# A change to a kernel

A Trainium2 kernel in Tile. Each change is traced through the code before it is run; then its result is given, and at the end why.

## The inputs

The reference program's inputs, by name, type and shape:

~~~text
x: float32 [128, 128, 256]
adj: float32 [128, 128, 128]
L0_gnn_w_se: float32 [3, 256]
L0_gnn_b_se: float32 [3]
L0_gnn_conv1_w: float32 [256, 256, 1]
L0_gnn_bn1_g: float32 [256]
L0_gnn_bn1_b: float32 [256]
L0_gnn_bn1_m: float32 [256]
L0_gnn_bn1_v: float32 [256]
L0_gnn_conv2_w: float32 [256, 256, 17]
L0_gnn_bn2_g: float32 [256]
L0_gnn_bn2_b: float32 [256]
L0_gnn_bn2_m: float32 [256]
L0_gnn_bn2_v: float32 [256]
L0_gnn_w_msg: float32 [256, 256]
L0_gnn_b_msg: float32 [256]
L0_gnn_w_ih: float32 [768, 512]
L0_gnn_b_ih: float32 [768]
L0_gnn_w_hh: float32 [768, 256]
L0_gnn_b_hh: float32 [768]
L1_gnn_W1: float32 [5, 256, 512]
L1_gnn_b1: float32 [5, 512]
L1_gnn_W2: float32 [5, 512, 256]
L1_gnn_b2: float32 [5, 256]
L1_gnn_fusion_w: float32 [5]
~~~

## The kernel

This version passes the check below.

~~~python
from contextlib import ExitStack
import concourse.bass as bass
import concourse.tile as tile
from concourse import mybir
from concourse.masks import make_identity
from concourse._compat import with_exitstack
F32 = mybir.dt.float32
AF = mybir.ActivationFunctionType
ALU = mybir.AluOpType
AX = mybir.AxisListType
P = 128
EPS = 1e-5
KW = 17
PAD = 8
BB = 4
HG = 64
OUTW = 64
LW = 80
NP_ = LW // 2
WCH = 64
NR = 2 * LW - P
PARTS = [32, 32, 32, 16, 16]
NN = 25
HID = 512
GROUPS = [
    (25, [(0, 25)]),
    (9, [(0, 9)]),
    (7, [(0, 1), (9, 6)]),
    (6, [(6, 3), (12, 3)]),
    (6, [(3, 3), (9, 3)]),
]
def _packs(size, s):
    k = -(-size * s // (P // s * s))
    b = [j * size // k for j in range(k + 1)]
    return [(b[j], b[j + 1] - b[j]) for j in range(k)]
def _chunks(size):
    out = []
    for g, (s, _) in enumerate(GROUPS):
        n = 513
        for b0, nb in _packs(size, s):
            if n + nb * s > 512:
                out.append((g, []))
                n = 0
            out[-1][1].append((b0, nb))
            n += nb * s
    return out
V_BN1, V_BN2, V_IH, V_HH, V_B1, V_B2 = 0, 8, 16, 22, 28, 48
NV = 58
STOP = object()
@with_exitstack
def gnn_kernel(ctx: ExitStack, tc: tile.TileContext, io, out: bass.AP):
    nc = tc.nc
    x, adjT = io["x"], io["adjT"]
    B, N, D = x.shape
    C = D // P
    NBLK = B // BB
    T = BB * N
    NBH = HG // BB
    NH = B // HG
    cst = ctx.enter_context(tc.tile_pool(name="cst", bufs=1))
    dram = ctx.enter_context(tc.tile_pool(name="dram", bufs=1, space=bass.MemoryType.DRAM))
    psum = ctx.enter_context(tc.tile_pool(name="psum", bufs=8, space=bass.MemoryType.PSUM))
    def bank():
        return psum.tile([P, 512], F32, tag="bank", name="bank")
    def row(name, n):
        return bass.AP(tensor=io[name].tensor, offset=io[name].offset, ap=[[0, P], [1, n]])
    gt = cst.tile([P, LW], F32)
    nc.sync.dma_start(gt, io["gt"])
    vec = cst.tile([P, NV], F32)
    nc.sync.dma_start(vec, io["vec"])
    wse3 = cst.tile([P, C, 3], F32)
    nc.sync.dma_start(wse3, io["wse"].rearrange("(c p) o -> p c o", p=P))
    bse = cst.tile([67, 1], F32)
    nc.gpsimd.memset(bse, 0.0)
    for r in (0, 32, 64):
        nc.sync.dma_start(bse[r:r + 3, :], io["bse"])
    fd = cst.tile([P, 2 * LW], F32)
    nc.sync.dma_start(fd, io["fd"])
    idm = cst.tile([P, N], F32)
    nc.sync.dma_start(idm, io["idm"])
    wc1 = cst.tile([P, C, D], F32)
    nc.sync.dma_start(wc1, io["wc1"].rearrange("(c p) o -> p c o", p=P))
    ident = cst.tile([P, P], F32)
    make_identity(nc, ident)
    mhalf = cst.tile([P, BB], F32)
    nc.gpsimd.memset(mhalf, -0.5)
    bn = cst.tile([P, 2, 2, C], F32)
    for j, v0 in enumerate((V_BN1, V_BN2)):
        g, b, m, v = (vec[:, v0 + 2 * q:v0 + 2 * q + 2] for q in range(4))
        sc, sh = bn[:, j, 0, :], bn[:, j, 1, :]
        ve = cst.tile([P, C], F32, name=f"bnve{j}")
        nc.vector.tensor_scalar(ve, v, EPS, None, op0=ALU.add)
        rs = cst.tile([P, C], F32, name=f"bnrs{j}")
        nc.gpsimd.tensor_tensor(rs, ve, mhalf[:, :C], op=ALU.pow)
        nc.vector.tensor_mul(sc, g, rs)
        nc.vector.tensor_mul(ve, m, sc)
        nc.vector.tensor_sub(sh, b, ve)
    sc2, sh2 = bn[:, 1, 0, :], bn[:, 1, 1, :]
    bnb = cst.tile([P, 2 * C, P], F32)
    nc.vector.tensor_copy(bnb, bn[:, 0].rearrange("p q c -> p (q c)")[:, :, None].to_broadcast([P, 2 * C, P]))
    psb = bank()
    for q in range(2 * C):
        nc.tensor.matmul(psb[:, q * P:(q + 1) * P], bnb[:, q, :], ident, start=True, stop=True)
    bnr = cst.tile([P, 2, D], F32)
    nc.scalar.copy(bnr.rearrange("p q d -> p (q d)"), psb)
    sh1 = bnr[:, 1, :]
    nc.vector.tensor_mul(wc1, wc1, bnr[:, 0:1, :].to_broadcast([P, C, D]))
    brz = cst.tile([P, 4], F32)
    nc.vector.tensor_add(brz, vec[:, V_IH:V_IH + 4], vec[:, V_HH:V_HH + 4])
    wms = cst.tile([P, C, D], F32)
    bms = cst.tile([P, D], F32)
    wih = cst.tile([P, 2 * C, 3 * D], F32)
    whh = cst.tile([P, C, 3 * D], F32)
    fw = cst.tile([P, 5], F32)
    def layernorm(wk, dst, src, n):
        st = wk.tile([P, BB, 6], F32, tag="st", name="st", bufs=2)
        mv = wk.tile([P, BB, 2], F32, tag="mv", name="mv", bufs=2)
        for b in range(BB):
            nc.vector.bn_stats(st[:n, b, :], src[:n, b, :])
            nc.vector.bn_aggr(mv[:n, b, :], st[:n, b, :])
        ve = wk.tile([P, BB], F32, tag="ve", name="ve", bufs=2)
        nc.vector.tensor_scalar(ve[:n], mv[:n, :, 1], EPS, None, op0=ALU.add)
        rs = wk.tile([P, BB], F32, tag="rs", name="rs", bufs=2)
        nc.gpsimd.tensor_tensor(rs[:n], ve[:n], mhalf[:n, :BB], op=ALU.pow)
        for b in range(BB):
            nc.vector.tensor_scalar(dst[:n, b, :], src[:n, b, :], mv[:n, b, 0:1], rs[:n, b:b + 1],
                                    op0=ALU.subtract, op1=ALU.mult)
    htd = [dram.tile([P, C, T], F32, tag=f"ht{i}", name=f"htd{i}") for i in range(NBLK)]
    vd = dram.tile([C, D // WCH, P, LW, WCH], F32, tag="vd", name="vd")
    yd = [dram.tile([HG, 2, LW, D], F32, tag=f"yd{h}", name=f"yd{h}") for h in range(NH)]
    def weight_spectra(pool, c, q):
        w2 = pool.tile([P, WCH // 4, P], F32, tag="w2", name="w2", bufs=2)
        nc.sync.dma_start(w2, io["w2t"][:, c, q])
        sp = pool.tile([P, LW, WCH], F32, tag="sp", name="sp", bufs=2)
        for t in range(WCH // 16):
            ps = [bank() for _ in range(4)]
            for j in range(4):
                for r in range(4):
                    nc.tensor.matmul(ps[r][:, j * LW:(j + 1) * LW], w2[32 * r:32 * r + KW, 4 * t + j, :],
                                     gt[32 * r:32 * r + KW, :], start=True, stop=True)
            for r in range(4):
                o0 = t * 16 + 4 * r
                dst, s = sp[:, :, o0:o0 + 4], ps[r][:, :4 * LW].rearrange("p (j d) -> p d j", j=4)
                if r % 2:
                    nc.vector.tensor_copy(dst, s)
                else:
                    nc.scalar.copy(dst, s)
            yield
        nc.sync.dma_start(vd[c, q], sp)
    def head(wk, X, i):
        xt = wk.tile([P, BB, D], F32, tag="xt", name="xt", bufs=2)
        nc.sync.dma_start(xt, x[i * BB:(i + 1) * BB].rearrange("b n d -> n b d"))
        ln = wk.tile([P, BB, D], F32, tag="ln", name="ln", bufs=2)
        layernorm(wk, ln, xt, P)
        ht = wk.tile([P, C, T], F32, tag="ht", name="ht", bufs=2)
        for c in range(C):
            ps = bank()
            for b in range(BB):
                nc.tensor.transpose(ps[:, b * N:(b + 1) * N], ln[:, b, c * P:(c + 1) * P], ident)
            nc.scalar.activation(ht[:, c, :], ps, AF.Relu)
        nc.scalar.dma_start(htd[i], ht)
        h1 = wk.tile([P, BB, D], F32, tag="h1", name="h1", bufs=2)
        for h in range(BB // 2):
            ps = bank()
            pv = ps.rearrange("p (b d) -> p b d", b=2)
            for bb in range(2):
                b = 2 * h + bb
                for c in range(C):
                    nc.tensor.matmul(pv[:, bb, :], ht[:, c, b * N:(b + 1) * N], wc1[:, c, :],
                                     start=c == 0, stop=c == C - 1)
            hv = h1[:, 2 * h:2 * h + 2, :]
            nc.vector.tensor_tensor(hv, pv, sh1[:, None, :].to_broadcast([P, 2, D]), op=ALU.add)
            nc.scalar.activation(hv, hv, AF.Relu)
        yield
        g0 = (i * BB) % HG
        for c in range(C):
            xv = X[:, c].rearrange("p a k (w g) -> p (a k) w g", w=2)
            for h in range(BB // 2):
                ps = bank()
                for bb in range(2):
                    nc.tensor.matmul(ps[:, bb * 2 * LW:(bb + 1) * 2 * LW], h1[:, 2 * h + bb, c * P:(c + 1) * P], fd,
                                     start=True, stop=True)
                s = ps[:, :4 * LW].rearrange("p (g w d) -> p d w g", g=2, w=2)
                dst = xv[:, :, :, g0 + 2 * h:g0 + 2 * h + 2]
                for w in range(2):
                    if h:
                        nc.vector.tensor_copy(dst[:, :, w], s[:, :, w])
                    else:
                        nc.scalar.copy(dst[:, :, w], s[:, :, w])
        yield
    def heads(wk, X, h, between=None):
        todo = None
        for i in range(h * NBH, (h + 1) * NBH):
            nxt = head(wk, X, i)
            next(nxt)
            if between:
                between()
            if todo:
                next(todo)
            todo = nxt
        next(todo)
    def spectral(bp, X, h):
        for p0 in range(0, NP_, 4):
            ys = bp.tile([P, 4, 2, D], F32, tag="ys", name="ys", bufs=2)
            for p in range(p0, p0 + 4):
                if p % 2 == 0:
                    v = bp.tile([P, C, D // WCH, 4, WCH], F32, tag="v", name="v", bufs=3)
                    for c in range(C):
                        nc.sync.dma_start(v[:, c], vd[c, :, :, 2 * p:2 * p + 4, :].rearrange("q i d o -> i q d o"))
                vr, vi = v[:, :, :, 2 * (p % 2), :], v[:, :, :, 2 * (p % 2) + 1, :]
                a, d = X[:, :, p, 0, :], X[:, :, p, 1, :]
                y = ys[:, p - p0]
                ps = bank()
                if p == 0:
                    for k, (u, w) in enumerate(((a, vr), (d, vi))):
                        for c in range(C):
                            nc.tensor.matmul(ps[:, k * D:(k + 1) * D], u[:, c], w[:, c], start=c == 0, stop=c == C - 1)
                    nc.scalar.copy(y.rearrange("p k o -> p (k o)"), ps)
                    continue
                s = bp.tile([P, C, P], F32, tag="s", name="s", bufs=2)
                nc.vector.scalar_tensor_tensor(s, a, -2.0, d, op0=ALU.mult, op1=ALU.subtract)
                vs = bp.tile([P, C, D // WCH, WCH], F32, tag="vs", name="vs", bufs=3)
                nc.gpsimd.tensor_tensor(vs, vr, vi, op=ALU.add)
                p1 = bank()
                for c in range(C):
                    nc.tensor.matmul(p1[:, :D], a[:, c], vs[:, c], start=c == 0, stop=c == C - 1)
                k1 = bp.tile([P, D], F32, tag="k1", name="k1", bufs=2)
                nc.scalar.copy(k1, p1[:, :D])
                for k, (u, w) in enumerate(((s, vi), (d, vr))):
                    for c in range(C):
                        nc.tensor.matmul(ps[:, k * D:(k + 1) * D], u[:, c], w[:, c], start=c == 0, stop=c == C - 1)
                nc.vector.tensor_tensor(y, ps.rearrange("p (k o) -> p k o", k=2),
                                        k1[:, None, :].to_broadcast([P, 2, D]), op=ALU.add)
            for w in range(2):
                nc.scalar.dma_start(yd[h][:, w, 2 * p0:2 * p0 + 8, :].rearrange("g d o -> g (d o)"),
                                    ys[w * HG:(w + 1) * HG].rearrange("p a k o -> p (a k o)"))
    with ExitStack() as es:
        xp = es.enter_context(tc.tile_pool(name="xp", bufs=1))
        hk = es.enter_context(tc.tile_pool(name="hk", bufs=1))
        X = xp.tile([P, C, NP_, 2, P], F32)
        with ExitStack() as ws:
            wp = ws.enter_context(tc.tile_pool(name="wp", bufs=1))
            spectra = [weight_spectra(wp, c, q) for c in range(C) for q in range(D // WCH)]
            def some_spectra():
                for _ in range(4):
                    while spectra and next(spectra[0], STOP) is STOP:
                        spectra.pop(0)
            heads(hk, X, 0, some_spectra)
            while spectra:
                some_spectra()
        bp = es.enter_context(tc.tile_pool(name="bp", bufs=1))
        nc.sync.dma_start(wms, io["wms"].rearrange("(c p) o -> p c o", p=P))
        nc.sync.dma_start(bms, row("bms", D))
        nc.sync.dma_start(fw, row("fw", 5))
        nc.sync.dma_start(wih, io["wih"].rearrange("(c p) o -> p c o", p=P))
        nc.sync.dma_start(whh, io["whh"].rearrange("(c p) o -> p c o", p=P))
        spectral(bp, X, 0)
        for h in range(1, NH):
            heads(hk, X, h)
            spectral(bp, X, h)
    wk = ctx.enter_context(tc.tile_pool(name="wk", bufs=1))
    l1 = ctx.enter_context(tc.tile_pool(name="l1", bufs=2))
    loaded, hts = {}, {}
    def load(i):
        h, g0 = divmod(i * BB, HG)
        ht = wk.tile([P, C, T], F32, tag="ht", name="ht", bufs=3)
        nc.sync.dma_start(ht, htd[i])
        at = wk.tile([P, BB, N], F32, tag="at", name="at", bufs=2)
        nc.sync.dma_start(at, adjT[i * BB:(i + 1) * BB].rearrange("b m n -> m b n"))
        y = yd[h].rearrange("g w d o -> g (w d) o")[g0:g0 + BB]
        ym = wk.tile([P, BB, D], F32, tag="ym", name="ym", bufs=2)
        nc.sync.dma_start(ym, y[:, :P, :].rearrange("g r o -> r g o"))
        yr = wk.tile([P, D], F32, tag="yr", name="yr", bufs=2)
        for b in range(BB):
            nc.sync.dma_start(yr[b * NR:(b + 1) * NR, :], y[b, P:, :])
        xt = wk.tile([P, BB, D], F32, tag="xt", name="xt", bufs=3)
        nc.sync.dma_start(xt, x[i * BB:(i + 1) * BB].rearrange("b n d -> n b d"))
        loaded[i] = xt, at, ym, yr
        hts[i] = ht
    w1 = l1.tile([P, 5, C, HID], F32, bufs=1)
    w2 = l1.tile([P, 5, HID // P, D], F32, bufs=1)
    idr = wk.tile([P, T], F32)
    nc.sync.dma_start(idr, io["idr"])
    lt = wk.tile([67, T], F32)
    rt = wk.tile([67, T], F32)
    wse = wk.tile([P, C, 67], F32)
    nc.gpsimd.memset(wse, 0.0)
    for r in (0, 32, 64):
        nc.vector.tensor_copy(wse[:, :, r:r + 3], wse3)
    nc.gpsimd.memset(lt, 0.0)
    nc.gpsimd.memset(rt, 0.0)
    nc.gpsimd.memset(lt[32:35, :], -1.0)
    nc.gpsimd.memset(rt[64:67, :], -1.0)
    fmx = cst.tile([P, 1], F32)
    nc.vector.reduce_max(fmx, fw, axis=AX.X)
    fsb = cst.tile([P, 5], F32)
    nc.vector.tensor_scalar(fsb, fw, fmx, None, op0=ALU.subtract)
    fex = cst.tile([P, 5], F32)
    nc.scalar.activation(fex, fsb, AF.Exp)
    fsm = cst.tile([P, 1], F32)
    nc.vector.reduce_sum(fsm, fex, axis=AX.X)
    frc = cst.tile([P, 1], F32)
    nc.vector.reciprocal(frc, fsm)
    nw = cst.tile([P, 5], F32)
    nc.vector.tensor_scalar(nw, fex, frc, None, op0=ALU.mult)
    nb2 = cst.tile([P, 5, C], F32)
    nc.vector.tensor_mul(nb2, vec[:, V_B2:V_B2 + 5 * C].rearrange("p (g c) -> p g c", c=C),
                         nw[:, :, None].to_broadcast([P, 5, C]))
    bmask = {}
    for s, _ in GROUPS:
        if s in bmask:
            continue
        nb = P // s
        bm = cst.tile([P, nb], F32, name=f"bm{s}")
        nc.gpsimd.memset(bm, 1.0)
        nc.gpsimd.affine_select(out=bm, in_=bm, compare_op=ALU.is_ge, fill=0.0, base=0,
                                pattern=[[-s, nb]], channel_multiplier=1)
        nc.gpsimd.affine_select(out=bm, in_=bm, compare_op=ALU.is_ge, fill=0.0, base=s - 1,
                                pattern=[[s, nb]], channel_multiplier=-1)
        bmask[s] = bm
    A_s, xcs, msgs, outs = {}, {}, {}, {}
    def conv_out(i):
        ht = hts[i]
        _, _, ym, yr = loaded[i]
        xc = wk.tile([P, C, T], F32, tag="xc", name="xc", bufs=2)
        for o in range(C):
            ps = bank()
            nc.tensor.matmul(ps, yr[:, o * P:(o + 1) * P], idr, start=True, stop=False)
            for b in range(BB):
                nc.tensor.matmul(ps[:, b * N:(b + 1) * N], ym[:, b, o * P:(o + 1) * P], idm,
                                 start=False, stop=b == BB - 1)
            u = wk.tile([P, T], F32, tag="el", name="u", bufs=6)
            nc.vector.scalar_tensor_tensor(u, ps, sc2[:, o:o + 1], ht[:, o, :], op0=ALU.mult, op1=ALU.add)
            nc.scalar.activation(xc[:, o, :], u, AF.Relu, bias=sh2[:, o:o + 1])
            yield
        xcs[i] = xc
    def edge_terms(i):
        ht = hts[i]
        ps = bank()
        for c in range(C):
            nc.tensor.matmul(ps[:67, :], wse[:, c, :], ht[:, c, :], start=c == 0, stop=c == C - 1)
        nc.vector.tensor_scalar(lt[0:3, :], ps[0:3, :], bse[0:3, :], 2.0, op0=ALU.add, op1=ALU.mult)
        nc.vector.tensor_scalar(rt[0:3, :], ps[0:3, :], bse[0:3, :], None, op0=ALU.add)
        nc.scalar.activation(rt[32:35, :], ps[32:35, :], AF.Square, bias=bse[32:35, :])
        nc.scalar.activation(lt[64:67, :], ps[64:67, :], AF.Square, bias=bse[64:67, :])
    def edges(i):
        _, at, _, _ = loaded[i]
        pd = bank()
        for b in range(BB):
            s = slice(b * N, (b + 1) * N)
            nc.tensor.matmul(pd[:, s], lt[:, s], rt[:, s], start=True, stop=True)
        e = wk.tile([P, BB, N], F32, tag="e", name="e", bufs=2)
        nc.scalar.activation(e.rearrange("p b n -> p (b n)"), pd, AF.Exp)
        nc.vector.tensor_mul(e, e, at)
        A_s[i] = e
    def messages(i):
        ht = hts[i]
        msg = wk.tile([P, BB, D], F32, tag="msg", name="msg", bufs=2)
        for h in range(BB // 2):
            ps = bank()
            pv = ps.rearrange("p (b d) -> p b d", b=2)
            for bb in range(2):
                b = 2 * h + bb
                for c in range(C):
                    nc.tensor.matmul(pv[:, bb, :], ht[:, c, b * N:(b + 1) * N], wms[:, c, :],
                                     start=c == 0, stop=c == C - 1)
            mh = msg[:, 2 * h:2 * h + 2, :]
            nc.vector.tensor_tensor(mh, pv, bms[:, None, :].to_broadcast([P, 2, D]), op=ALU.add)
            nc.scalar.activation(mh, mh, AF.Relu)
        msgs[i] = msg
    def gates(i, between):
        ht, xc, e, msg = hts.pop(i), xcs.pop(i), A_s.pop(i), msgs.pop(i)
        xn = wk.tile([P, C, T], F32, tag="xn", name="xn")
        for c in range(C):
            ps = bank()
            for b in range(BB):
                nc.tensor.matmul(ps[:, b * N:(b + 1) * N], msg[:, b, c * P:(c + 1) * P], e[:, b, :],
                                 start=True, stop=True)
            if c:
                nc.vector.tensor_copy(xn[:, c, :], ps)
            else:
                nc.scalar.copy(xn[:, c, :], ps)
            between()
        hs = [ht[:, c, :] for c in range(C)]
        ins = [xc[:, c, :] for c in range(C)] + [xn[:, c, :] for c in range(C)]
        def product(col, with_in, with_h):
            ps = bank()
            terms = []
            if with_h:
                terms += [(whh[:, c, col:col + P], a) for c, a in enumerate(hs)]
            if with_in:
                terms += [(wih[:, c, col:col + P], a) for c, a in enumerate(ins)]
            for j, (w, a) in enumerate(terms):
                nc.tensor.matmul(ps, w, a, start=j == 0, stop=j == len(terms) - 1)
            between()
            return ps
        phs = [product(2 * D + q * P, False, True) for q in range(C)]
        o = wk.tile([P, C, T], F32, tag="o", name="o")
        for q in range(C):
            ph = phs[q]
            pr = product(q * P, True, True)
            r = wk.tile([P, T], F32, tag="el", name="r", bufs=6)
            nc.scalar.activation(r, pr, AF.Sigmoid, bias=brz[:, q:q + 1])
            pi = product(2 * D + q * P, True, False)
            nc.vector.scalar_tensor_tensor(r, ph, vec[:, V_HH + 4 + q:V_HH + 5 + q], r, op0=ALU.add, op1=ALU.mult)
            nn = wk.tile([P, T], F32, tag="el", name="nn", bufs=6)
            nc.vector.tensor_add(nn, pi, r)
            nc.scalar.activation(nn, nn, AF.Tanh, bias=vec[:, V_IH + 4 + q:V_IH + 5 + q])
            pz = product(D + q * P, True, True)
            z = wk.tile([P, T], F32, tag="el", name="z", bufs=6)
            nc.scalar.activation(z, pz, AF.Sigmoid, bias=brz[:, 2 + q:3 + q])
            nc.vector.tensor_sub(o[:, q, :], ht[:, q, :], nn)
            nc.vector.tensor_mul(o[:, q, :], o[:, q, :], z)
            nc.vector.tensor_add(o[:, q, :], o[:, q, :], nn)
        outs[i] = o
    def back(i):
        xt, _, _, _ = loaded.pop(i)
        o = outs.pop(i)
        for h in range(BB // 2):
            ps = bank()
            pv = ps.rearrange("p (b d) -> p b d", b=2)
            for bb in range(2):
                b = 2 * h + bb
                for c in range(C):
                    nc.tensor.transpose(pv[:, bb, c * P:(c + 1) * P], o[:, c, b * N:(b + 1) * N], ident)
            nc.vector.tensor_add(xt[:, 2 * h:2 * h + 2, :], pv, xt[:, 2 * h:2 * h + 2, :])
        k, b0 = where[i]
        for g, (s, runs) in enumerate(GROUPS):
            at = 0
            dst = xg[k][g][b0 * s:(b0 + BB) * s, :].rearrange("(b m) d -> m b d", b=BB)
            for r0, rn in runs:
                nc.sync.dma_start(dst[at:at + rn], xt[r0:r0 + rn])
                at += rn
        nc.sync.dma_start(out[i * BB:(i + 1) * BB, NN:, :].rearrange("b n d -> n b d"), xt[NN:, :, :])
    xg = [[dram.tile([size * s, D], F32, tag=f"xg{k}_{g}", name=f"xg{k}_{g}") for g, (s, _) in enumerate(GROUPS)]
          for k, size in enumerate(PARTS)]
    first_of = [sum(PARTS[:k]) for k in range(len(PARTS) + 1)]
    where = [next((k, i * BB - first_of[k]) for k in range(len(PARTS)) if i * BB < first_of[k + 1])
             for i in range(NBLK)]
    def pack_rows(k, g, b0, nb):
        s = GROUPS[g][0]
        n = nb * s
        adj = l1.tile([P, NN], F32, tag="adj", name="adj", bufs=4)
        r0 = (first_of[k] + b0) * s
        nc.sync.dma_start(adj[:n, :s], io[f"adj{g}"][r0:r0 + n, :])
        hg = l1.tile([P, D], F32, tag="hg", name="hg", bufs=4)
        nc.sync.dma_start(hg[:n], xg[k][g][b0 * s:b0 * s + n, :])
        deg = l1.tile([P, 5], F32, tag="deg", name="deg", bufs=4)
        st = l1.tile([P, 6], F32, tag="st", name="st", bufs=4)
        pw = l1.tile([P, 4], F32, tag="pw", name="pw", bufs=4)
        nc.vector.reduce_sum(deg[:n, 0:1], adj[:n, :s], axis=AX.X)
        nc.vector.tensor_scalar(deg[:n, 0:1], deg[:n, 0:1], 1.0, None, op0=ALU.add)
        nc.vector.tensor_scalar(deg[:n, 1:2], deg[:n, 0:1], 0.0, None, op0=ALU.is_equal)
        nc.vector.tensor_add(pw[:n, 0:1], deg[:n, 0:1], deg[:n, 1:2])
        nc.vector.bn_stats(st[:n], hg[:n])
        nc.vector.bn_aggr(deg[:n, 2:4], st[:n])
        nc.vector.tensor_scalar(pw[:n, 1:2], deg[:n, 3:4], EPS, None, op0=ALU.add)
        nc.gpsimd.tensor_tensor(pw[:n, 2:4], pw[:n, 0:2], mhalf[:n, 0:2], op=ALU.pow)
        dinv = deg[:n, 4:5]
        nc.vector.tensor_sub(dinv, pw[:n, 2:3], deg[:n, 1:2])
        nc.vector.tensor_scalar(hg[:n], hg[:n], deg[:n, 2:3], pw[:n, 3:4], op0=ALU.subtract, op1=ALU.mult)
        nc.scalar.activation(hg[:n], hg[:n], AF.Relu)
        bd = l1.tile([P, P], F32, tag="bd", name="bd", bufs=3)
        nc.vector.scalar_tensor_tensor(
            bd[:n, :n].rearrange("p (b m) -> p b m", b=nb), adj[:n, None, :s].to_broadcast([n, nb, s]), dinv,
            bmask[s][:n, :nb, None].to_broadcast([n, nb, s]), op0=ALU.mult, op1=ALU.mult)
        nc.vector.scalar_tensor_tensor(bd[:n, :n], ident[:n, :n], dinv, bd[:n, :n], op0=ALU.mult, op1=ALU.add)
        return hg, bd, dinv
    def pack_adj(n, hg, bd, dinv):
        pt = bank()
        nc.tensor.transpose(pt[:n, :n], bd[:n, :n], ident[:n, :n])
        nt = l1.tile([P, P], F32, tag="nt", name="nt", bufs=8)
        nc.vector.tensor_scalar(nt[:n, :n], pt[:n, :n], dinv, None, op0=ALU.mult)
        return hg, nt
    def layer1(k):
        f = l1.tile([P, C, max(PARTS), NN], F32, tag="f", name="f", bufs=1)
        chunks = _chunks(PARTS[k])
        packs = [(g, b0, nb) for g, ps in chunks for b0, nb in ps]
        rows, ready, late = {}, {}, []
        def prepare(j):
            if j + 3 < len(packs):
                rows[j + 3] = pack_rows(k, *packs[j + 3])
            if 0 <= j + 1 < len(packs):
                g, _, nb = packs[j + 1]
                ready[j + 1] = pack_adj(nb * GROUPS[g][0], *rows.pop(j + 1))
        def last(g, b0, nb, s2, nt):
            s, runs = GROUPS[g]
            n = nb * s
            po = bank()
            for c in range(C):
                nc.tensor.matmul(po[:, c * P:c * P + n], s2[:n, c * P:(c + 1) * P], nt[:n, :n], start=True, stop=True)
            og = None if g == 0 else l1.tile([P, C, P], F32, tag="og", name="og", bufs=2)
            for c in range(C):
                dst = og[:, c, :n] if g else f[:, c, b0:b0 + nb, :].rearrange("p b m -> p (b m)")
                nc.scalar.activation(dst, po[:, c * P:c * P + n], AF.Relu, bias=nb2[:, g, c:c + 1], scale=nw[:, g:g + 1])
            if g:
                at = 0
                ov = og[:, :, :n].rearrange("p c (b m) -> p c b m", b=nb)
                for r0, rn in runs:
                    for c in range(C):
                        fv = f[:, c, b0:b0 + nb, r0:r0 + rn]
                        nc.vector.tensor_add(fv, fv, ov[:, c, :, at:at + rn])
                    at += rn
        for j in range(-3, 0):
            prepare(j)
            yield
        j = 0
        for g, ps_ in chunks:
            s = GROUPS[g][0]
            tot = sum(nb for _, nb in ps_) * s
            ax = l1.tile([P, C, 512], F32, tag="ax", name="ax", bufs=2)
            nts, at = [], 0
            for _, nb in ps_:
                n = nb * s
                prepare(j)
                hg, nt = ready.pop(j)
                j += 1
                ps = bank()
                for c in range(C):
                    nc.tensor.matmul(ps[:, c * P:c * P + n], hg[:n, c * P:(c + 1) * P], nt[:n, :n], start=True, stop=True)
                nc.vector.tensor_copy(ax[:, :, at:at + n], ps[:, :C * P].rearrange("p (c m) -> p c m", c=C)[:, :, :n])
                nts.append(nt)
                at += n
                if late:
                    last(*late.pop(0))
                yield
            hh = l1.tile([P, HID // P, 512], F32, tag="hh", name="hh", bufs=1)
            for q in range(HID // P):
                ps = bank()
                for c in range(C):
                    nc.tensor.matmul(ps[:, :tot], w1[:, g, c, q * P:(q + 1) * P], ax[:, c, :tot],
                                     start=c == 0, stop=c == C - 1)
                b1 = vec[:, V_B1 + 4 * g + q:V_B1 + 4 * g + q + 1]
                if q % 2:
                    nc.vector.tensor_scalar(hh[:, q, :tot], ps[:, :tot], b1, 0.0, op0=ALU.add, op1=ALU.max)
                else:
                    nc.scalar.activation(hh[:, q, :tot], ps[:, :tot], AF.Relu, bias=b1)
                if late:
                    last(*late.pop(0))
                yield
            at = 0
            for (b0, nb), nt in zip(ps_, nts):
                n = nb * s
                ps = bank()
                for q in range(HID // P):
                    nc.tensor.matmul(ps[:n, :D], hh[:, q, at:at + n], w2[:, g, q, :], start=q == 0, stop=q == HID // P - 1)
                s2 = l1.tile([P, D], F32, tag="s2", name="s2", bufs=3)
                nc.scalar.copy(s2[:n, :], ps[:n, :D])
                at += n
                if late:
                    last(*late.pop(0))
                late.append((g, b0, nb, s2, nt))
                yield
        while late:
            last(*late.pop(0))
            yield
        n = BB * NN
        for b0 in range(0, PARTS[k], BB):
            x1 = l1.tile([P, D], F32, tag="x1", name="x1", bufs=3)
            nc.sync.dma_start(x1[:n], xg[k][0][b0 * NN:b0 * NN + n, :])
            ps = bank()
            for c in range(C):
                nc.tensor.transpose(ps[:n, c * P:(c + 1) * P], f[:, c, b0:b0 + BB, :].rearrange("p b m -> p (b m)"), ident)
            nc.vector.tensor_add(x1[:n], x1[:n], ps[:n, :D])
            for b in range(BB):
                nc.sync.dma_start(out[first_of[k] + b0 + b, :NN, :], x1[b * NN:(b + 1) * NN, :])
            yield
    def before_gates(i):
        edge_terms(i)
        yield
        messages(i)
        yield
        edges(i)
        yield
        yield from conv_out(i)
    def after_gates(i):
        back(i)
        yield
    load(0)
    load(1)
    for _ in before_gates(0):
        pass
    for g in range(5):
        nc.sync.dma_start(w1[:, g], io["w1"][g].rearrange("(c p) o -> p c o", p=P))
        nc.sync.dma_start(w2[:, g], io["w2"][g].rearrange("(c p) o -> p c o", p=P))
    layer1s = []
    for i in range(NBLK):
        first = []
        if i + 1 < NBLK:
            first.append(before_gates(i + 1))
        if i:
            first.append(after_gates(i - 1))
        def step():
            for q, k in ((first, 1), (layer1s, 2 if i * BB > first_of[-2] else 1)):
                for _ in range(k):
                    while q and next(q[0], STOP) is STOP:
                        q.pop(0)
        if i + 2 < NBLK:
            load(i + 2)
        gates(i, step)
        while first:
            step()
        for k in range(len(PARTS)):
            if i * BB == first_of[k + 1]:
                layer1s.append(layer1(k))
    for _ in after_gates(NBLK - 1):
        pass
    layer1s.append(layer1(len(PARTS) - 1))
    while layer1s:
        step()
def _spectral_constants():
    import numpy as np
    f = np.arange(1, NP_)
    def rows(t):
        t = np.asarray(t)
        c = np.cos(2 * np.pi * np.outer(np.arange(NP_ + 1), t) / LW)
        s = np.sin(2 * np.pi * np.outer(np.arange(NP_ + 1), t) / LW)
        return c, s
    gt = np.zeros((P, NP_, 2))
    fd = np.zeros((P, 2, NP_, 2))
    inv = np.zeros((2, NP_, 2, P))
    c, s = rows(np.arange(KW))
    for r in range(4):
        k = slice(32 * r, 32 * r + KW)
        gt[k, 0, 0], gt[k, 0, 1] = c[0], c[NP_]
        gt[k, 1:, 0], gt[k, 1:, 1] = c[f].T, s[f].T
    for w in range(2):
        n0, n1 = max(0, w * OUTW - PAD), min(P, w * OUTW + OUTW + PAD)
        c, s = rows(np.arange(n0, n1) - (w * OUTW - PAD))
        fd[n0:n1, w, 0, 0], fd[n0:n1, w, 0, 1] = c[0], c[NP_]
        fd[n0:n1, w, 1:, 0], fd[n0:n1, w, 1:, 1] = c[f].T, (-s[f] - c[f]).T
        c, s = rows(np.arange(OUTW))
        n = slice(w * OUTW, (w + 1) * OUTW)
        inv[w, 0, 0, n], inv[w, 0, 1, n] = c[0] / LW, c[NP_] / LW
        inv[w, 1:, 0, n], inv[w, 1:, 1, n] = 2 * c[f] / LW, -2 * s[f] / LW
    inv = inv.reshape(2 * LW, P)
    idr = np.zeros((BB, NR, BB, P))
    for b in range(BB):
        idr[b, :, b] = inv[P:]
    d = {"gt": gt.reshape(P, LW), "fd": fd.reshape(P, 2 * LW), "idm": inv[:P], "idr": idr.reshape(P, BB * P)}
    return {k: np.ascontiguousarray(v, dtype=np.float32) for k, v in d.items()}
def _lay_out(a):
    import numpy as np
    cc = np.ascontiguousarray
    def cols(v):
        return v.reshape(-1, P).T
    w = {k[7:]: v for k, v in a.items() if k.startswith("L0_gnn_")}
    l = {k[7:]: v for k, v in a.items() if k.startswith("L1_gnn_")}
    d = {"x": cc(a["x"]), "adjT": cc(a["adj"].transpose(0, 2, 1))}
    d["vec"] = cc(np.concatenate(
        [cols(w[f"bn{j}_{q}"]) for j in (1, 2) for q in "gbmv"]
        + [cols(w["b_ih"]), cols(w["b_hh"]), cols(l["b1"]), cols(l["b2"])], axis=1))
    d["wse"] = cc(w["w_se"].T)
    d["bse"] = cc(w["b_se"].reshape(3, 1))
    d["wc1"] = cc(w["conv1_w"][:, :, 0].T)
    w2 = w["conv2_w"].reshape(-1, WCH // 16, 4, 4, 2, P, KW).transpose(2, 6, 4, 0, 1, 3, 5)
    d["w2t"] = np.zeros((4, 32) + w2.shape[2:], np.float32)
    d["w2t"][:, :KW] = w2
    d["w2t"] = d["w2t"].reshape(P, 2, -1, WCH // 4, P)
    d.update(_spectral_constants())
    d["wms"] = cc(w["w_msg"].T)
    d["bms"] = cc(w["b_msg"])
    d["wih"] = cc(w["w_ih"].T)
    d["whh"] = cc(w["w_hh"].T)
    d["w1"] = cc(l["W1"])
    d["w2"] = cc(l["W2"])
    d["fw"] = cc(l["fusion_w"])
    for g, (s, runs) in enumerate(GROUPS):
        idx = [r0 + j for r0, rn in runs for j in range(rn)]
        d[f"adj{g}"] = cc(a["adj"][:, idx][:, :, idx].reshape(-1, s))
    return d
def kernel(**inputs):
    import numpy as np
    import concourse.bacc as bacc
    from concourse.bass_utils import run_bass_kernel_spmd
    data = _lay_out({k: np.asarray(v) for k, v in inputs.items()})
    nc = bacc.Bacc("TRN2", target_bir_lowering=False, num_devices=1)
    arrays, io = {}, {}
    for name, a in data.items():
        arrays[f"in_{name}_dram"] = a
        io[name] = nc.dram_tensor(f"in_{name}_dram", a.shape, mybir.dt.from_np(a.dtype), kind="ExternalInput").ap()
    out = nc.dram_tensor("out_0_dram", data["x"].shape, F32, kind="ExternalOutput").ap()
    with tile.TileContext(nc) as tc:
        gnn_kernel(tc, io, out)
    r = run_bass_kernel_spmd(nc, [arrays], core_ids=[0])
    return r.results[0]["out_0_dram"]
~~~

## The check

Each version is built for the chip and then run in the instruction-level simulator with its race detector on. The run must end, and the outputs must be finite and agree with the reference within bounds. A version can fail by a data race, a semaphore race, a deadlock, NaN or inf, wrong values, a read of memory that it has not written, or a refusal by the build. The simulator fills memory that was never written with NaN and refuses most reads of bytes that still belong to an earlier tile. Tile gives a tile its slot at its first write; tiles of one tag take their slots in the order in which the code first writes them, while other ready work may be reordered; a deadlock over slots is found when the kernel is built.

## Change 1, to the kernel above

~~~diff
--- before.py
+++ after.py
@@ -68,12 +68,6 @@
     nc.sync.dma_start(gt, io["gt"])
     vec = cst.tile([P, NV], F32)
     nc.sync.dma_start(vec, io["vec"])
-    wse3 = cst.tile([P, C, 3], F32)
-    nc.sync.dma_start(wse3, io["wse"].rearrange("(c p) o -> p c o", p=P))
-    bse = cst.tile([67, 1], F32)
-    nc.gpsimd.memset(bse, 0.0)
-    for r in (0, 32, 64):
-        nc.sync.dma_start(bse[r:r + 3, :], io["bse"])
     fd = cst.tile([P, 2 * LW], F32)
     nc.sync.dma_start(fd, io["fd"])
     idm = cst.tile([P, N], F32)
@@ -107,8 +101,8 @@
     nc.vector.tensor_mul(wc1, wc1, bnr[:, 0:1, :].to_broadcast([P, C, D]))
     brz = cst.tile([P, 4], F32)
     nc.vector.tensor_add(brz, vec[:, V_IH:V_IH + 4], vec[:, V_HH:V_HH + 4])
-    wms = cst.tile([P, C, D], F32)
-    bms = cst.tile([P, D], F32)
+    wms = cst.tile([P, C, D + 3], F32)
+    bms = cst.tile([P, D + 3], F32)
     wih = cst.tile([P, 2 * C, 3 * D], F32)
     whh = cst.tile([P, C, 3 * D], F32)
     fw = cst.tile([P, 5], F32)
@@ -250,7 +244,7 @@
                 some_spectra()
         bp = es.enter_context(tc.tile_pool(name="bp", bufs=1))
         nc.sync.dma_start(wms, io["wms"].rearrange("(c p) o -> p c o", p=P))
-        nc.sync.dma_start(bms, row("bms", D))
+        nc.sync.dma_start(bms, row("bms", D + 3))
         nc.sync.dma_start(fw, row("fw", 5))
         nc.sync.dma_start(wih, io["wih"].rearrange("(c p) o -> p c o", p=P))
         nc.sync.dma_start(whh, io["whh"].rearrange("(c p) o -> p c o", p=P))
@@ -281,16 +275,10 @@
     w2 = l1.tile([P, 5, HID // P, D], F32, bufs=1)
     idr = wk.tile([P, T], F32)
     nc.sync.dma_start(idr, io["idr"])
-    lt = wk.tile([67, T], F32)
-    rt = wk.tile([67, T], F32)
-    wse = wk.tile([P, C, 67], F32)
-    nc.gpsimd.memset(wse, 0.0)
-    for r in (0, 32, 64):
-        nc.vector.tensor_copy(wse[:, :, r:r + 3], wse3)
-    nc.gpsimd.memset(lt, 0.0)
-    nc.gpsimd.memset(rt, 0.0)
-    nc.gpsimd.memset(lt[32:35, :], -1.0)
-    nc.gpsimd.memset(rt[64:67, :], -1.0)
+    lr = wk.tile([P, 2, BB, 32], F32)
+    nc.gpsimd.memset(lr, 0.0)
+    nc.gpsimd.memset(lr[:, 0, :, 3:4], -1.0)
+    nc.gpsimd.memset(lr[:, 1, :, 4:5], 1.0)
     fmx = cst.tile([P, 1], F32)
     nc.vector.reduce_max(fmx, fw, axis=AX.X)
     fsb = cst.tile([P, 5], F32)
@@ -318,7 +306,7 @@
         nc.gpsimd.affine_select(out=bm, in_=bm, compare_op=ALU.is_ge, fill=0.0, base=s - 1,
                                 pattern=[[s, nb]], channel_multiplier=-1)
         bmask[s] = bm
-    A_s, xcs, msgs, outs = {}, {}, {}, {}
+    A_s, xcs, msgs, outs, lrs = {}, {}, {}, {}, {}
     def conv_out(i):
         ht = hts[i]
         _, _, ym, yr = loaded[i]
@@ -334,40 +322,44 @@
             nc.scalar.activation(xc[:, o, :], u, AF.Relu, bias=sh2[:, o:o + 1])
             yield
         xcs[i] = xc
-    def edge_terms(i):
+    def messages(i):
         ht = hts[i]
+        msg = wk.tile([P, BB, D], F32, tag="msg", name="msg", bufs=2)
+        for b in range(BB):
+            ps = bank()
+            for c in range(C):
+                nc.tensor.matmul(ps[:, :D + 3], ht[:, c, b * N:(b + 1) * N], wms[:, c, :], start=c == 0, stop=c == C - 1)
+            nc.vector.tensor_tensor(msg[:, b, :], ps[:, :D], bms[:, :D], op=ALU.add)
+            nc.vector.tensor_tensor(lr[:, 1, b, 0:3], ps[:, D:D + 3], bms[:, D:], op=ALU.add)
+            if b % 2:
+                nc.scalar.activation(msg[:, b - 1:b + 1, :], msg[:, b - 1:b + 1, :], AF.Relu)
+                if b == 1:
+                    yield
+        msgs[i] = msg
+        sv = lr[:, 1, :, 0:3]
+        nc.vector.tensor_scalar(lr[:, 0, :, 0:3], sv, 2.0, None, op0=ALU.mult)
+        s2 = wk.tile([P, BB, 3], F32, tag="sse", name="sse", bufs=2)
+        nc.vector.tensor_mul(s2, sv, sv)
+        nc.vector.reduce_sum(lr[:, 1, :, 3:4], s2, axis=AX.X)
+        nc.vector.tensor_scalar(lr[:, 0, :, 4:5], lr[:, 1, :, 3:4], -1.0, None, op0=ALU.mult)
+        yield
         ps = bank()
-        for c in range(C):
-            nc.tensor.matmul(ps[:67, :], wse[:, c, :], ht[:, c, :], start=c == 0, stop=c == C - 1)
-        nc.vector.tensor_scalar(lt[0:3, :], ps[0:3, :], bse[0:3, :], 2.0, op0=ALU.add, op1=ALU.mult)
-        nc.vector.tensor_scalar(rt[0:3, :], ps[0:3, :], bse[0:3, :], None, op0=ALU.add)
-        nc.scalar.activation(rt[32:35, :], ps[32:35, :], AF.Square, bias=bse[32:35, :])
-        nc.scalar.activation(lt[64:67, :], ps[64:67, :], AF.Square, bias=bse[64:67, :])
+        for k in range(2):
+            nc.tensor.transpose(ps[:, k * P:(k + 1) * P], lr[:, k].rearrange("p b r -> p (b r)"), ident)
+        lrt = wk.tile([P, 2, P], F32, tag="lrt", name="lrt", bufs=2)
+        nc.vector.tensor_copy(lrt, ps[:, :2 * P].rearrange("p (k m) -> p k m", k=2))
+        lrs[i] = lrt
     def edges(i):
         _, at, _, _ = loaded[i]
+        lrt = lrs.pop(i)
         pd = bank()
         for b in range(BB):
-            s = slice(b * N, (b + 1) * N)
-            nc.tensor.matmul(pd[:, s], lt[:, s], rt[:, s], start=True, stop=True)
+            r = slice(32 * b, 32 * b + 5)
+            nc.tensor.matmul(pd[:, b * N:(b + 1) * N], lrt[r, 0, :], lrt[r, 1, :], start=True, stop=True)
         e = wk.tile([P, BB, N], F32, tag="e", name="e", bufs=2)
         nc.scalar.activation(e.rearrange("p b n -> p (b n)"), pd, AF.Exp)
         nc.vector.tensor_mul(e, e, at)
         A_s[i] = e
-    def messages(i):
-        ht = hts[i]
-        msg = wk.tile([P, BB, D], F32, tag="msg", name="msg", bufs=2)
-        for h in range(BB // 2):
-            ps = bank()
-            pv = ps.rearrange("p (b d) -> p b d", b=2)
-            for bb in range(2):
-                b = 2 * h + bb
-                for c in range(C):
-                    nc.tensor.matmul(pv[:, bb, :], ht[:, c, b * N:(b + 1) * N], wms[:, c, :],
-                                     start=c == 0, stop=c == C - 1)
-            mh = msg[:, 2 * h:2 * h + 2, :]
-            nc.vector.tensor_tensor(mh, pv, bms[:, None, :].to_broadcast([P, 2, D]), op=ALU.add)
-            nc.scalar.activation(mh, mh, AF.Relu)
-        msgs[i] = msg
     def gates(i, between):
         ht, xc, e, msg = hts.pop(i), xcs.pop(i), A_s.pop(i), msgs.pop(i)
         xn = wk.tile([P, C, T], F32, tag="xn", name="xn")
@@ -566,13 +558,10 @@
                 nc.sync.dma_start(out[first_of[k] + b0 + b, :NN, :], x1[b * NN:(b + 1) * NN, :])
             yield
     def before_gates(i):
-        edge_terms(i)
-        yield
-        messages(i)
-        yield
-        edges(i)
+        yield from messages(i)
         yield
         yield from conv_out(i)
+        edges(i)
     def after_gates(i):
         back(i)
         yield
@@ -650,16 +639,14 @@
     d["vec"] = cc(np.concatenate(
         [cols(w[f"bn{j}_{q}"]) for j in (1, 2) for q in "gbmv"]
         + [cols(w["b_ih"]), cols(w["b_hh"]), cols(l["b1"]), cols(l["b2"])], axis=1))
-    d["wse"] = cc(w["w_se"].T)
-    d["bse"] = cc(w["b_se"].reshape(3, 1))
     d["wc1"] = cc(w["conv1_w"][:, :, 0].T)
     w2 = w["conv2_w"].reshape(-1, WCH // 16, 4, 4, 2, P, KW).transpose(2, 6, 4, 0, 1, 3, 5)
     d["w2t"] = np.zeros((4, 32) + w2.shape[2:], np.float32)
     d["w2t"][:, :KW] = w2
     d["w2t"] = d["w2t"].reshape(P, 2, -1, WCH // 4, P)
     d.update(_spectral_constants())
-    d["wms"] = cc(w["w_msg"].T)
-    d["bms"] = cc(w["b_msg"])
+    d["wms"] = cc(np.concatenate([w["w_msg"], w["w_se"]]).T)
+    d["bms"] = cc(np.concatenate([w["b_msg"], w["b_se"]]))
     d["wih"] = cc(w["w_ih"].T)
     d["whh"] = cc(w["w_hh"].T)
     d["w1"] = cc(l["W1"])
~~~

### Trace

1. The hunks, in order.
- `cst`: `wse3`, `bse` and their DMAs and memset go.
- `cst`: `wms` becomes `[P, C, 259]`, `bms` becomes `[P, 259]`.
- The `bms` DMA reads `D + 3` elements.
- `wk`: `lt`, `rt`, `wse` go; `lr` `[128, 2, 4, 32]` comes, with three GpSimd memsets.
- New dict `lrs`.
- `edge_terms` goes. `messages` becomes a generator with one bank per batch, 259 columns; it writes `lr`, tags `sse` and `lrt` (bufs 2) and two transposes. `edges` contracts `lrt[32b:32b+5]` into one bank `pd`.
- `before_gates` reorders to `messages`, `conv_out`, `edges`.
- Host: `wms` and `bms` are concatenated with `w_se` and `b_se`.

2. Shapes. `D = 256`, `C = 2`, `N = 128`, `T = 512`, `NBLK = 32`. `w_msg` is `[256, 256]` and `w_se` `[3, 256]`, so the concatenation is `[259, 256]` and its transpose `[256, 259]`. Rearranged as `(c p) o -> p c o` it is `[128, 2, 259]`, the tile's shape. `row("bms", 259)` reads a 259-element vector. Both DMAs are issued before `spectral(bp, X, 0)`, ahead of `messages(0)` in the trace. `ps[:, :259]` is 1036 bytes, inside a 2 KiB bank.

3. Accumulation in `messages`. Each `b` takes a fresh `bank()`; `c = 0` has `start=True`, `c = 1` adds. One group per bank. VectorE reads `ps[:, :256]` and `ps[:, 256:259]`, each with one PSUM input and one SBUF input, both written by that group. The Relu at `b = 1` covers `msg[:, 0:2]` and at `b = 3` covers `msg[:, 2:4]`, so all four batches are rectified. The `se` columns get no Relu, as in the removed `edge_terms`.

4. Who writes `lr` before the first read? `memset(lr, 0.0)` covers all 1024 bytes per partition. `lr[:, 0, :, 3]` is -1 and `lr[:, 1, :, 4]` is 1. Per block: `lr[:, 1, b, 0:3] = s`, `lr[:, 0, :, 0:3] = 2s`, `lr[:, 1, :, 3] = |s|²` by `reduce_sum` over the three squares in `s2`, `lr[:, 0, :, 4] = -|s|²`. The constants are never overwritten. The memsets write the same partitions, hence the same Q7 core each, and the builder tracks the overlap in one tile. Columns 5..31 stay 0, so the transposes read no unwritten byte.

5. Algebra. After the transpose, `lrt[32b + r, k, n] = lr[n, k, b, r]`. Left rows for node n: `2s_n` (three), `-1`, `-|s_n|²`. Right rows for node m: `s_m` (three), `|s_m|²`, `1`. The sum is `2 s_n·s_m - |s_m|² - |s_n|²`. The old form gave `2 s_n·s_m` from rows 0..2, `-1 × s_m²` from rows 32..34 and `s_n² × -1` from rows 64..66. The two agree.

6. Is the single `lr` overwritten too early? Block i+1 writes `lr` in `messages(i+1)`, traced during `gates(i)`. The transposes of block i were traced in `before_gates(i)`, which is drained before `gates(i)`. The write-after-read is within one tile and the builder orders it. `lrt` is written whole by `tensor_copy` from `ps[:, :256]`, which both transposes fill; transposes of one row tile, as these two are, into disjoint columns with nothing accumulating are sound.

7. Reorder of `before_gates`. `edges(i+1)` now runs at the generator's last `next`. `gates(i+1)` pops `A_s`, `xcs`, `msgs` only after `first` is drained, so each key exists. `loaded[i+1]` is popped by `back(i+1)` in iteration i+2, later still.

8. Slots. In `gates(i)` the `between` calls are: 1 and 2 after the `xn` copies, 3 and 4 in `phs`, 5 to 10 in the two `q` trips. The new generator needs steps: `b = 0, 1`; `b = 2, 3` and the squares; transposes; `conv_out` o = 0; o = 1; `edges`; the seventh onward falls to `back(i-1)`, reached inside step 6 because `next` returns `STOP` and the loop moves on. `e` with bufs 2: `e(i+1)` is written at step 6, `e(i)` was last read before step 2. `at` with bufs 2: `load(i+2)` needs the slot of `at(i)`, read by `edges(i)` in iteration i-1. `xt` bufs 3 is unchanged: `load(i+2)` waits on `back(i-1)`, which needs `o(i-1)` and banks only. `el` with bufs 6: `u` tiles are freed by their own activation. PSUM: long-held banks are `phs[0]`, `phs[1]`, `pr`, `pi` or `pz`, at most four, and the stepped work frees each bank after its own readers. No cycle appears.

9. Space. `cst` grows by 24 + 12 bytes per partition less `wse3` and `bse`. `wk` loses 2048 + 2048 + 536 bytes and gains 1024 + 2×48 + 2×1024. The second phase shrinks.

10. The matmuls of `edges`. For `b = 0`: `lrt[0:5, 0, :]`, `lrt[0:5, 1, :]` into `pd[:, 0:128]`. For `b = 1`: partitions 32..36 into `pd[:, 128:256]`. For `b = 2`: 64..68 into `pd[:, 256:384]`. For `b = 3`: 96..100 into `pd[:, 384:512]`. The Trainium skill, "TensorE: Matmul & The Clock Gate", states that the row tile follows the operands' start partition at 0, 32, 64 or 96, and that matmuls in distinct row groups run concurrently. So the starts are legal, and these are four different row tiles with K = 5. The old loop used `lt[:, s]` and `rt[:, s]`, all starting at partition 0: one row tile.

11. Do the four writes collide? `pd = bank()` is taken once, outside the loop. Each output has M = 128, so it covers all four quadrants of that one bank. The Trainium skill, "PSUM — Partial Sum Buffer", states that different row tiles may not access one bank at the same time, that software must synchronise them, and that two such writes into one bank and quadrant raised the collision error; disjoint columns do not help. Matmuls start and end in program order, but that order does not stop them from overlapping in time.

12. Does any line order them? The four matmuls are adjacent on TensorE. None reads what another writes, and all inputs come from the single `tensor_copy(lrt, ...)`, so all four are ready together. The builder gives two TensorE instructions queue order only, which does not cover different row tiles. The code adds no manual dependency. `weight_spectra` also uses four row tiles, but it takes `ps = [bank() for _ in range(4)]` and writes `ps[r]`, one bank per row tile; `edges` lacks that separation. Nothing closes the suspicion.

13. Weighing. Shapes, first writes, algebra, slots and space hold. One fault remains: four row-tile matmuls write the bank `pd` unordered, first met in `edges(0)` at the end of `before_gates(0)`, on every schedule. A refusal at build time is the second possibility, since the pattern is static, but the printed lines show a conflict and no illegal operand. The forecast is a PSUM bank conflict reported as a data race.

Verdict before the run: it fails with a data race (chance of passing: 10 in 100).

### Result

The version failed with a data race.

~~~text
PsumBankConflict: PSUM bank conflict (core 0): PE WRITE(bank_4718) and the earlier PE WRITE(bank_4718) both use PSUM bank 2, partitions 0-31, and nothing orders them: the earlier instruction is PE instruction #1781 and engine PE is only synchronized with PE instructions through #1770. PSUM collision: two Tensor Engine matmuls from different row tiles (stationary operands at SBUF partitions 0 and 32, tiling mode 32x128) write the same PSUM bank quadrant (partitions 0-127 and 0-127) without ordering. The PE array runs different row tiles of one tiling mode concurrently; on trn2 this is NRT error 1004 (PSUM_COLLISION) at 4 or more fp32 columns per matmul and silently wrong sums at 1-2 columns.
Prior Instruction I-4719 :  PE Matmult wait:S[DVE_49]>=858 out=[dt.float32@bank_4718_set:[[512, 128], [1, 128]]] in=[dt.float32@lrt_4697_set+128:[[256, 5], [1, 128]], dt.float32@lrt_4697_set:[[256, 5], [1, 128]]] start_tensor_calc=True stop_tensor_calc=True tile_size=(32, 128) tile_position=(0, 0) 
Current Instruction I-4720 :  PE Matmult out=[dt.float32@bank_4718_set+128:[[512, 128], [1, 128]]] in=[dt.float32@lrt_4697_set+8320:[[256, 5], [1, 128]], dt.float32@lrt_4697_set+8192:[[256, 5], [1, 128]]] start_tensor_calc=True stop_tensor_calc=True tile_size=(32, 128) tile_position=(32, 0) 
~~~

## Trying a fix

Steps 10 to 12 found this: I-4719 at tile_position (0, 0) and I-4720 at (32, 0) are the `b = 0` and `b = 1` matmuls of `edges`, both writing `bank_4718` in PSUM bank 2. The repair gives each row tile its own PSUM tile.

~~~diff
--- before.py
+++ after.py
@@ -353,10 +353,10 @@
         _, at, _, _ = loaded[i]
         lrt = lrs.pop(i)
-        pd = bank()
+        e = wk.tile([P, BB, N], F32, tag="e", name="e", bufs=2)
         for b in range(BB):
+            pd = bank()
             r = slice(32 * b, 32 * b + 5)
-            nc.tensor.matmul(pd[:, b * N:(b + 1) * N], lrt[r, 0, :], lrt[r, 1, :], start=True, stop=True)
-        e = wk.tile([P, BB, N], F32, tag="e", name="e", bufs=2)
-        nc.scalar.activation(e.rearrange("p b n -> p (b n)"), pd, AF.Exp)
+            nc.tensor.matmul(pd[:, :N], lrt[r, 0, :], lrt[r, 1, :], start=True, stop=True)
+            nc.scalar.activation(e[:, b, :], pd[:, :N], AF.Exp)
         nc.vector.tensor_mul(e, e, at)
         A_s[i] = e
~~~

Each matmul writes a fresh bank, and that slot is reused only after its Exp has read it, so no two row tiles meet in one bank. The four Exp slices fill `e` before the multiply. Three more banks are taken per block, but each is read at once; with `phs` and one product held, eight slots suffice. SBUF use is unchanged. The remaining risk is a second fault that this stop hid in the later blocks. Chance of passing: 90 in 100.

The patched version passed the check.

The pass confirms that the conflict is gone and that the eight bank slots suffice; it also shows no second fault behind it. The patched version was not run on a chip. The patch cures the fault: the four row tiles stay free to overlap, since each has its own PSUM tile. It gives up the single Exp over all four batches for four Exp slices. `weight_spectra` already separates its row tiles and needs no mending.

## Why change 1 failed

The rule comes from the Trainium skill, "PSUM — Partial Sum Buffer": different row tiles may not write one bank quadrant at the same time, and software must order them. The original kernel was protected because `lt[:, s]` and `rt[:, s]` all started at partition 0, one row tile. The fault would matter on a chip too: each matmul writes 128 fp32 columns, and that page reports error 1004 from 4 columns up.

The trace in hindsight. The forecast was right, and steps 10 to 12 decided it. The result settles the doubt of step 13: the build accepted the kernel and the simulator reported the conflict. Step 2 used `D = 256` and the shape of `w_se`, and the pass of the patched version agrees with them. The result bears out step 12 on how the builder treats two TensorE writes to one bank.

To carry over. When a change packs several small contractions at different 32-partition offsets of one SBUF tile, check the start partition of each matmul's operands against its PSUM bank. Matmuls from different row tiles of one tiling mode whose outputs share a bank quadrant need separate banks, a wait or an explicit drain between them, operands that start at one partition, or merging into one masked matmul; disjoint columns are not enough.
